# A change to a kernel

A Trainium2 kernel in raw Bass. Each change is traced through the code before it is run; then its result is given, and at the end why.

## The inputs

From the reference program:

~~~python
kernel_name = 'mk_early_fusion_d1_tok_img1024_r4_aae693'
~~~

The reference program's inputs, by name, type and shape:

~~~text
x: float32 [64, 3, 96, 96]
txt: float32 [64, 77, 256]
L0_tok_W: float32 [256, 768]
L0_tok_b: float32 [256]
L0_tok_cls_token: float32 [1, 1, 256]
L0_tok_pos_enc: float32 [1, 37, 256]
L0_attn_W_in: float32 [256, 1024]
L0_attn_conv_w: float32 [512, 4]
L0_attn_conv_b: float32 [512]
L0_attn_W_x: float32 [512, 48]
L0_attn_W_dt: float32 [16, 512]
L0_attn_b_dt: float32 [512]
L0_attn_A_log: float32 [512, 16]
L0_attn_D: float32 [512]
L0_attn_W_out: float32 [512, 256]
L0_ffn_index_b: int32 [512]
L0_ffn_index_t: int32 [512]
L0_ffn_sw1: float32 [128, 256]
L0_ffn_sb1: float32 [128]
L0_ffn_sw2: float32 [128, 256]
L0_ffn_sb2: float32 [128]
L0_ffn_sw3: float32 [256, 128]
L0_ffn_sb3: float32 [256]
L0_ffn_s_ln_g: float32 [128]
L0_ffn_s_ln_b: float32 [128]
L0_ffn_sg_w: float32 [1, 256]
L0_ffn_sg_b: float32 [1]
L0_ffn_eg_w: float32 [8, 256]
L0_ffn_eg_b: float32 [8]
L0_ffn_exp_bias: float32 [8]
L0_ffn_ew1: float32 [8, 128, 256]
L0_ffn_eb1: float32 [8, 128]
L0_ffn_ew2: float32 [8, 128, 256]
L0_ffn_eb2: float32 [8, 128]
L0_ffn_ew3: float32 [8, 256, 128]
L0_ffn_eb3: float32 [8, 256]
L0_ffn_sel_ln_g: float32 [128]
L0_ffn_sel_ln_b: float32 [128]
~~~

## The kernel

This version passes the check below. Parts that the changes do not touch are left out, as marked.

~~~python
from contextlib import ExitStack
import concourse.bass as bass
from concourse import mybir
ALU = mybir.AluOpType
ACT = mybir.ActivationFunctionType
AX = mybir.AxisListType
F32 = mybir.dt.float32
I32 = mybir.dt.int32
P = 128
EPS = 1e-5
BIG = 1e30
A_TOP = -1e-26
ON_POOL = (1, 3, 8, 10, 12, 14)
def fusion_kernel(nc, x_patches, txt_t, tok_w, tok_b, cls_t, pos_t, w_in, conv_w, conv_b, w_x, w_dt, b_dt,
                  a_log, d_skip, w_out, index_b, index_t, sw1, sb1, sw2, sb2, sw3, sb3, s_ln_g, s_ln_b,
                  gate_w, sg_b, eg_b, exp_bias, ew1, eb1, ew2, eb2, ew3, eb3, sel_ln_g, sel_ln_b, out):
    GROUPS, _, FK, IMG2 = x_patches.shape
    SEQ = 2
    IMG = IMG2 // SEQ
    TXT = txt_t.shape[-1]
    T = 1 + IMG + TXT
    TOK = SEQ * T
    DM = out.shape[2]
    DC = DM // P
    DI = d_skip.shape[0] * d_skip.shape[1]
    CH = DI // P
# ... lines 27 to 30 left out
    NS = NQ * NI
# ... lines 32 to 35 left out
    R = w_dt.shape[0]
    H = sw3.shape[0]
    BATCH = GROUPS * SEQ
    ROWS = BATCH * T
    XRING, SLOTS, HRING = 8, 2, 5
# ... lines 41 to 43 left out
    E = gate_w.shape[2] - 1
# ... lines 45 to 53 left out
    with ExitStack() as whole:
        def sem(name):
            return whole.enter_context(nc.semaphore(name))
        def sb_in(stack, name, shape, dt=F32):
            return stack.enter_context(nc.sbuf_tensor(name, shape, dt))
        psum = whole.enter_context(nc.psum_tensor("psum", [P, 8, 512], F32))
# ... lines 60 to 70 left out
        with ExitStack() as ctx:
            def sb(name, shape, dt=F32):
                return sb_in(ctx, name, shape, dt)
# ... lines 74 to 79 left out
            cb = sb("cb", [P, CH])
            conv_d = sb("conv_d", [P, CH, TAPS, P])
            wx = sb("wx", [P, CH, 2 * NS + R])
            wdt = sb("wdt", [64, DI])
            a_neg = sb("a_neg", [P, CH, J, NI])
            dsk = sb("dsk", [P, CH])
            skip_w = sb("skip_w", [P, CH, P])
            wout = sb("wout", [P, CH, DM])
# ... lines 88 to 102 left out
            h0 = sb("h0", [P, HRING, DC, TOK])
            xh = sb("xh", [P, 2, DC, TOK])
            sq = sb("sq", [P, DC, TOK])
            lnv = sb("lnv", [P, TOK])
# ... lines 107 to 114 stand in the diff
            bbc = sb("bbc", [P, 2, NI, TOK])
            cbc = sb("cbc", [P, 2, NI, TOK])
            delta4 = sb("delta4", [P, 2, J, 2, TOK])
            u4 = sb("u4", [P, 2, J, 2, TOK])
            xr = sb("xr", [P, XRING, J, TOK])
            y = sb("y", [P, 2, CH, TOK])
# ... lines 121 to 128 left out
            gate = sb("gate", [P, TOK])
            vv = sb("vv", [P, TOK])
            vsq = sb("vsq", [P, TOK])
# ... lines 132 to 169 left out
            at = in_u[:, 0:2 * E * H].rearrange("p (m e h) -> p m e h", m=2, e=E)
# ... lines 171 to 180 left out
            YB, AB, BB, CB = 4, 5, 6, 7
            def slot(k):
                lo = (k % SLOTS) * 1024
                return flat[:, lo:lo + UNIT]
# ... lines 185 to 190 stand in the diff
                return h2[:, g % 2]
            def gate_of(g):
                return {GROUPS - 2: sq[:, 0], GROUPS - 1: xh[:, 0, 0]}.get(g, gate[:])
            def vv_of(g):
                return {GROUPS - 2: sq[:, 1], GROUPS - 1: xh[:, 0, 1]}.get(g, vv[:])
            def ffn_free(e, g):
                if g == GROUPS - 2:
                    e.wait_ge(var_mm, GROUPS)
                elif g == GROUPS - 1:
# ... lines 200 to 202 left out
            def f12_ps(g):
                return psum[:, ffn_bank(g), 0:2 * TOK].rearrange("p (a t) -> p a t", a=2)
            def vc_ps(g):
                return psum[:, ffn_bank(g), 0:TOK]
            def vvar_ps(g):
                return psum[:, ffn_bank(g), TOK:2 * TOK]
            def f3_ps(g):
                return psum[0:T, ffn_bank(g), 0:SEQ * DM].rearrange("p (s d) -> p s d", s=SEQ)
            dbl_ps = psum[0:2 * NS + R, BB, 0:TOK]
            x2t_ps = psum[:, BB, 0:DC * TOK].rearrange("p (c s t) -> p c s t", c=DC, s=SEQ)
            tok_ps = psum[:, CB, 0:DC * 2 * IMG2].rearrange("p (c h t) -> p c h t", c=DC, h=2)
            var_ps = psum[:, CB, 0:TOK]
# ... lines 215 to 217 left out
            def conv_bank(half):
                return pair((CB, BB)[half])
            def z_bank(half):
                return pair((AB, CB)[half])
# ... lines 222 to 278 left out
            tok_mm = sem("tok_mm")
            img_done = sem("img_done")
# ... lines 281 to 285 left out
            rstd_done = sem("rstd_done")
            xh_done = sem("xh_done")
# ... lines 288 to 296 stand in the diff
            b_in = sem("b_in")
            c_in = sem("c_in")
# ... lines 299 to 307 left out
            u_done = sem("u_done")
# ... lines 309 to 335 left out
            rs3_done = sem("rs3_done")
            vn_done = sem("vn_done")
# ... lines 338 to 356 left out
            def need(e, semaphore, value):
                if not isinstance(value, int) or value > 0:
                    e.wait_ge(semaphore, value)
            def runs(g):
                return not isinstance(g, int) or 0 <= g < GROUPS
# ... lines 362 to 378 left out
            with nc.Block() as block:
                @block.sync
                def _(sp):
                    def load_patches(g):
                        sp.dma_start(xp[:, :, g % 2], x_patches[g]).then_inc(xp_in, 16)
# ... lines 384 to 413 left out
                    def rows_out(buf, p, lo, done):
                        for q in range(NQ):
                            rows = bc_scratch[p, lo + q * NI:lo + (q + 1) * NI].rearrange("n t -> (n t)")
                            sp.dma_start(buf[q * DQ:(q + 1) * DQ, p].rearrange("p n t -> p (n t)"),
                                         rows.partition_broadcast(DQ)).then_inc(done, 16)
                    def before_first():
# ... lines 420 to 423 left out
                        for half in range(2):
                            sp.wait_ge(delta_done, 1 + half)
                            keep_delta(0, half)
                            sp.wait_ge(u_done, 1 + half)
                            keep_u(0, half)
                            spread_delta(0, half)
                            spread_u(0, half)
                            if half == 0:
# ... lines 432 to 438 stand in the diff
                        sp.wait_ge(h2_ev, GROUPS)
                        sp.dma_start(h2_groups[GROUPS - 1], h2_of(GROUPS - 1)[0:T]).then_inc(h2_out, 16)
                        sp.wait_ge(o_done, GROUPS - 2)
                        sp.dma_start(out_groups[GROUPS - 3], ob[0:T]).then_inc(out_out, 16)
                    def body(i):
                        p = (i + 1) % 2
                        if i == -1:
# ... lines 446 to 458 stand in the diff
                            sp.wait_ge(bc_out, 16 * (i + 2))
                            rows_out(bbc, p, 0, b_in)
# ... lines 461 to 464 left out
                        if runs(i + 1):
# ... lines 466 to 468 left out
                            for half in range(2):
                                sp.wait_ge(u_done, 2 * i + 3 + half)
                                keep_u(i + 1, half)
                            spread_half(i + 1, 0)
                        if runs(i - 3):
                            need(sp, out_out, 16 * (i - 2))
                        if runs(i + 3):
                            need(sp, h2_mm, i - 1)
# ... lines 477 to 494 left out
                    for a in range(2):
                        for half in range(2):
                            sp.dma_start(delta_scratch[a, half].rearrange("j d x -> (j d) x"),
                                         delta[:, 2 * half:2 * half + 2].rearrange("p c t -> p (c t)")).then_inc(delta_out_s[half], 16)
# ... lines 499 to 503 left out
                    def expert_biases():
                        sp.wait_ge(conv_mm, 2 * GROUPS)
# ... lines 506 to 516 left out
                def _(pe):
                    def project(p, bank, at):
                        for c in range(2):
                            for k in range(DC):
                                mm = pe.matmul(bank[:, c], win[:, k, at + c * P:at + (c + 1) * P], xh[:, p, k],
# ... lines 522 to 529 stand in the diff
                        for c in range(DC):
                            for k in range(FK):
                                mm = pe.matmul(tok_ps[:, c, g % 2:g % 2 + count].rearrange("p h t -> p (h t)"), tokw[:, k, c * P:(c + 1) * P],
                                               xp[:, k, g % 2:g % 2 + count].rearrange("p h t -> p (h t)"),
# ... lines 534 to 544 stand in the diff
                                mm = pe.matmul(pair(CB)[:, c], (cent_d if c == k else neg_mean)[:], h0[:, g % HRING, k],
                                               start=(k == 0), stop=(k == DC - 1))
                        mm.then_inc(cent_mm, 1)
                    def var(g):
                        pe.wait_ge(sq_done, g + 1)
                        for k in range(DC):
                            mm = pe.matmul(var_ps, mean_w[:], sq[:, k], start=(k == 0), stop=(k == DC - 1))
                        mm.then_inc(var_mm, 1)
                    def proj_x(g, p, half):
                        if half == 0:
                            pe.wait_ge(xh_done, g + 1)
                        elif runs(g - 4):
                            pe.wait_ge(x2t_ev, g - 3)
                        else:
                            need(pe, delta_done, 2 * g)
                        project(p, x_bank(half), 2 * half * P).then_inc(xi_mm, 1)
                    def convolve(g, half):
                        pe.wait_ge(xi_ev, 2 * g + 1 + half)
                        for c in range(2):
                            at = 2 * half + c
                            for t in range(TAPS):
                                mm = pe.matmul(conv_bank(half)[:, c].rearrange("p (s t) -> p s t", s=SEQ), conv_d[:, at, t],
                                               xi[:, at, :, t:t + T], start=(t == 0), stop=(t == TAPS - 1))
# ... lines 568 to 576 stand in the diff
                            pe.wait_ge(h2_ev, g - 1)
                        else:
                            pe.wait_ge(delta_done, 2 * g + 1)
                        project(p, z_bank(half), (CH + 2 * half) * P).then_inc(z_mm, 1)
# ... lines 581 to 596 stand in the diff
                                               dbl[32:33 + R, :], start=True, stop=True)
                            mm.then_inc(dt_mm, 1)
                    def reduce_states(i, k):
                        c, n = k // NI, k % NI
                        y_ps = pair(YB)[:, c % 2]
# ... lines 602 to 608 stand in the diff
                                           start=False, stop=(n == NI - 1))
                        mm.then_inc(red_mm, 1)
                    def out_proj(g):
                        pe.wait_ge(y_done, CH // 2 * (g + 1))
                        if runs(g + 2):
                            pe.wait_ge(delta_done, 2 * g + 5)
                        elif runs(g + 1):
# ... lines 616 to 618 left out
                        for s in range(SEQ):
# ... lines 620 to 622 left out
                            for c in range(CH):
                                mm = pe.matmul(h2_ps[:, s], y[:, g % 2, c, s * T:(s + 1) * T], wout[:, c],
                                               start=False, stop=(c == CH - 1))
                        mm.then_inc(h2_mm, 1)
                    def h2_turn(g):
# ... lines 628 to 632 left out
                        for k in range(DC):
                            for s in range(SEQ):
                                mm = pe.transpose(x2t_ps[:, k, s], h2n[0:T, s, k * P:(k + 1) * P], ident[0:T, 0:T])
                        mm.then_inc(x2t_mm, 1)
                    def ffn_in(g):
# ... lines 638 to 643 left out
                        for a in range(2):
                            for k in range(DC):
                                mm = pe.matmul(f12_ps(g)[:, a], w12[:, k, a * H:(a + 1) * H], x2t[:, k].rearrange("p s t -> p (s t)"),
                                               start=(k == 0), stop=(k == DC - 1))
                        mm.then_inc(f12_mm, 1)
# ... lines 649 to 655 stand in the diff
                    def v_var(g):
                        pe.wait_ge(vsq_done, g + 1)
                        pe.matmul(vvar_ps(g), mean_w[:], vsq[:], start=True, stop=True).then_inc(vvar_mm, 1)
                    def ffn_out(g):
                        if not isinstance(g, int) or g == 0:
                            pe.wait_ge(bias_in, 16 * 2 * SEQ)
                        elif g == GROUPS - 1:
                            pe.wait_ge(bias_in, 16 * 3 * SEQ)
                        pe.wait_ge(vn_done, g + 1)
                        for s in range(SEQ):
                            pe.matmul(f3_ps(g)[:, s], plus[0:T + 1], h2_of(g)[0:T + 1, s], start=True, stop=False)
                            mm = pe.matmul(f3_ps(g)[:, s], vv_of(g)[:, s * T:(s + 1) * T], w3[:], start=False, stop=True)
                        mm.then_inc(f3_mm, 1)
# ... lines 669 to 675 stand in the diff
                    def before_first():
                        proj_bcdt(0, 0)
                        proj_delta(0)
                        tokens(1, 1)
# ... lines 680 to 695 left out
                    def body(i):
# ... lines 697 to 701 left out
                        for k in range(UNITS):
                            if i == GROUPS - 1 and k == 13:
                                bias_rows()
                            if runs(i):
# ... lines 706 to 713 stand in the diff
                                center(i + 2)
                            if k == 3 and runs(i - 3):
# ... lines 716 to 770 left out
                    def turn_rows(m):
# ... lines 772 to 774 left out
                        for k in range(DC):
                            mm = pe.transpose(psum[:, YB, k * P:(k + 1) * P], xm[:, m, k * P:(k + 1) * P], ident[:])
                        mm.then_inc(xmt_mm, 1)
                    def gates(m):
# ... lines 779 to 781 left out
                        for k in range(DC):
                            mm = pe.matmul(psum[:, CB, m * (1 + E):(m + 1) * (1 + E)], xmt[:, k, m], gw[:, k],
                                           start=(k == 0), stop=(k == DC - 1))
                        mm.then_inc(gate_mm, 1)
                    def hidden(m, j):
# ... lines 787 to 793 left out
                        for half in range(2):
                            for k in range(DC):
                                mm = pe.matmul(psum[:, 2 * j + half, :], xmt[:, k, m],
# ... lines 797 to 799 left out
                    def turn_hot():
                        pe.wait_ge(gate_step, GATE_STEPS)
                        for m in range(MT):
                            mm = pe.transpose(psum[0:E, CB, m * P:(m + 1) * P], hot[:, m], ident[:])
                        mm.then_inc(hot_mm, 1)
                    def turn_out(m):
# ... lines 806 to 810 left out
                        for x in range(E):
                            mm = pe.transpose(psum[:, 4 + x // 4, (x % 4) * P:(x % 4 + 1) * P], a1[:, m, x], ident[:])
                        mm.then_inc(zt_mm, 1)
                    def expert_out(m):
# ... lines 815 to 820 left out
                        for x in range(E):
                            mm = pe.matmul(psum[:, BB + m % 2, 0:DM], zt[:, m % 2, x], e3[:, x], start=False, stop=(x == E - 1))
# ... lines 823 to 853 left out
                def _(act):
                    def exps(i, p, k):
# ... lines 856 to 862 left out
                        if back in ON_POOL:
                            need(act, scan_done, v - SLOTS + 1)
                        else:
                            need(act, c_dve, N_DVE * step + ON_DVE.index(back) + 1)
                        for j in range(J):
                            ins = nc.scalar.activation(slot(k)[:, j * TOK:(j + 1) * TOK], delta4[:, c // 2, j, c % 2], ACT.Exp,
                                                       scale=a_neg[:, c, j, n:n + 1])
                        ins.then_inc(exp_done, 1)
                    def center_out(g, p):
                        act.wait_ge(cent_mm, g + 1)
                        need(act, z_mm, 2 * g - 2)
                        nc.scalar.activation(xh[:, p], pair(CB), ACT.Copy).then_inc(cent_done, 1)
                    def square(g):
                        nc.scalar.activation(sq[:], pair(CB), ACT.Square).then_inc(sq_done, 1)
                    def rstd_out(g):
                        act.wait_ge(var_mm, g + 1)
                        nc.scalar.activation(lnv[:], var_ps, ACT.Ln, bias=eps[:, 0:1]).then_inc(lnv_done, 1)
                        act.wait_ge(lnv_done, g + 1)
                        nc.scalar.activation(rstd_ps, lnv[:], ACT.Exp, scale=-0.5).then_inc(rstd_done, 1)
                    def x_out(g, half):
                        act.wait_ge(xi_mm, 2 * g + 1 + half)
# ... lines 884 to 900 stand in the diff
                        nc.scalar.activation(dbl[0:2 * NS + R, :], dbl_ps, ACT.Copy).then_inc(dbl_ev, 1)
                    def softplus_abs(g):
                        act.wait_ge(dt_mm, 2 * g + 2)
                        need(act, delta_done, 2 * g)
                        nc.scalar.activation(in_banks(soft), dt_banks, ACT.Abs).then_inc(abs_done, 2)
                    def softplus_exp(g):
                        act.wait_ge(abs_done, 2 * g + 2)
                        nc.scalar.activation(soft[:], soft[:], ACT.Exp, scale=-1.0).then_inc(spe_done, 1)
                    def softplus_ln(g):
                        act.wait_ge(spe_done, g + 1)
                        nc.scalar.activation(soft[:], soft[:], ACT.Ln, bias=1.0).then_inc(spl_done, 1)
                    def h2_copy(g):
                        act.wait_ge(h2_mm, g + 1)
                        need(act, h2_out, 16 * g)
                        if g < GROUPS - 1:
                            need(act, f3_mm, g - 1)
                        else:
                            act.wait_ge(delta_done, 2 * GROUPS)
                        nc.scalar.activation(h2_of(g)[0:T], h2_ps, ACT.Copy).then_inc(h2_ev, 1)
                    def ln2_rstd(g):
                        act.wait_ge(mv2_done, g + 1)
                        nc.scalar.activation(lv2[0:T], mv2[0:T, :, 1], ACT.Ln, bias=eps[0:T, 0:1]).then_inc(lv2_done, 1)
                        act.wait_ge(lv2_done, g + 1)
                        nc.scalar.activation(rs2[0:T], lv2[0:T], ACT.Exp, scale=-0.5).then_inc(rs2_done, 1)
                    def h2_scale(g):
                        act.wait_ge(rs2_done, g + 1)
                        need(act, x2t_mm, g)
                        for s in range(SEQ):
                            ins = nc.scalar.activation(h2n[0:T, s], h2_of(g)[0:T, s], ACT.Copy, scale=rs2[0:T, s:s + 1])
                        ins.then_inc(h2n_done, 1)
                    def x2t_copy(g):
                        act.wait_ge(x2t_mm, g + 1)
                        nc.scalar.activation(x2t[:], x2t_ps, ACT.Copy).then_inc(x2t_ev, 1)
                    def ffn_sigmoid(g):
                        act.wait_ge(f12_mm, g + 1)
                        if g < GROUPS - 2:
                            need(act, vn_done, g)
                        else:
                            ffn_free(act, g)
                        nc.scalar.activation(gate_of(g), f12_ps(g)[:, 0], ACT.Exp, scale=-1.0, bias=neg_b1[:, 0:1]).then_inc(fe_done, 1)
                        act.wait_ge(fe_done, g + 1)
                        nc.scalar.activation(gate_of(g), gate_of(g), ACT.Ln, bias=1.0).then_inc(fl_done, 1)
                        act.wait_ge(fl_done, g + 1)
                        nc.scalar.activation(gate_of(g), gate_of(g), ACT.Exp, scale=-1.0).then_inc(fs_done, 1)
                    def v_square(g):
                        act.wait_ge(vc_mm, g + 1)
                        nc.scalar.activation(vsq[:], vc_ps(g), ACT.Square).then_inc(vsq_done, 1)
                    def ln3_rstd(g):
# ... lines 949 to 966 stand in the diff
                        window(-1, 1)
# ... lines 968 to 972 left out
                        square(1)
# ... lines 974 to 979 stand in the diff
                        h2_copy(GROUPS - 1)
# ... lines 981 to 984 left out
                    def body(i):
# ... lines 986 to 989 left out
                            return after_last()
# ... lines 991 to 998 stand in the diff
                                ln3_rstd(i - 3)
# ... lines 1000 to 1023 left out
                                x_out(i + 2, 0)
                            if k == 9 and runs(i - 2):
                                x2t_copy(i - 2)
                            if k == 13 and runs(i + 2):
                                x_out(i + 2, 1)
                    def first():
                        act.preload_act_table_set("natural_log_exp_and_others")
                        act.wait_ge(const_pool, CONST_POOL)
                        center_out(0, 0)
                        square(0)
# ... lines 1034 to 1037 left out
                        nc.scalar.activation(a_neg[:], a_neg[:], ACT.Exp).then_inc(const_act, 1)
# ... lines 1039 to 1051 left out
                    def expert_rstd(m):
                        act.wait_ge(lnm, 2 * m + 2)
                        nc.scalar.activation(mlv[:, m:m + 1], mmv[:, m, 1:2], ACT.Ln, bias=eps[:, 0:1]).then_inc(mlv_done, 1)
                        act.wait_ge(mlv_done, m + 1)
                        nc.scalar.activation(mrs[:, m:m + 1], mlv[:, m:m + 1], ACT.Exp, scale=-0.5).then_inc(mrs_done, 1)
                    def rows_copy(m):
                        act.wait_ge(xmt_mm, m + 1)
                        nc.scalar.activation(xmt[:, :, m], psum[:, YB, 0:DC * P].rearrange("p (k t) -> p k t", k=DC),
                                             ACT.Copy).then_inc(xmt_ev, 1)
                    def affine(m):
                        act.wait_ge(hot_rs, 4 * m + 4)
                        for x in range(E):
                            ins = nc.scalar.activation(a1[:, m, x], a1[:, m, x], ACT.Identity,
                                                       bias=ebs[:, m, x:x + 1], scale=ers[:, m, x:x + 1])
                        ins.then_inc(zn_done, 1)
# ... lines 1067 to 1098 left out
                    nc.scalar.activation(sc[:], sc[:], ACT.Exp, scale=-1.0).then_inc(gate_act, 1)
                    act.wait_ge(gate_step, GATE_STEPS - 3)
                    nc.scalar.activation(wts[:], two[:], ACT.Exp).then_inc(gate_act, 1)
                    gate_silu(0)
                    act.wait_ge(hot_mm, 1)
                    nc.scalar.activation(hot_t.rearrange("p m t -> p (m t)"), psum[0:E, CB, :], ACT.Copy).then_inc(hot_ev, 1)
# ... lines 1105 to 1115 left out
                def _(dve):
                    def scan(i, k):
# ... lines 1118 to 1121 left out
                        nc.vector.tensor_tensor_scan(x if k in ON_POOL else slot(k), slot(k), x, 0.0,
                                                     ALU.mult, ALU.add).then_inc(scan_done, 1)
                    def times_c(i, p, k):
# ... lines 1125 to 1129 left out
                        nc.vector.tensor_tensor(xr[:, k % XRING], slot(k).rearrange("p (j t) -> p j t", j=J),
                                                cbc[:, p, k % NI].unsqueeze(1).to_broadcast([P, J, TOK]),
                                                ALU.mult).then_inc(c_dve, 1)
# ... lines 1133 to 1139 stand in the diff
                        nc.vector.tensor_tensor(
                            h0[:, g % HRING].rearrange("p c (s t) -> p c s t", s=SEQ)[:, :, :, 1:1 + IMG],
                            tok_ps[:, :, g % 2].rearrange("p c (s t) -> p c s t", s=SEQ),
                            pos[:, :, 1:].unsqueeze(2).to_broadcast([P, DC, SEQ, IMG]), ALU.add).then_inc(img_done, 1)
                    def normalize(g, p):
                        dve.wait_ge(rstd_done, g + 1)
                        dve.wait_ge(cent_done, g + 1)
                        nc.vector.tensor_tensor(xh[:, p], xh[:, p], rstd_ps.unsqueeze(1).to_broadcast([P, DC, TOK]),
                                                ALU.mult).then_inc(xh_done, 1)
                    def first_delta(half):
                        lo, hi = 2 * half, 2 * half + 2
                        dve.wait_ge(spl_done, 1)
                        dve.wait_ge(delta_out_s[half], 32)
                        nc.vector.scalar_tensor_tensor(out=delta[:, lo:hi], in0=dt_bank(half), scalar=0.0, in1=soft[:, lo:hi],
# ... lines 1154 to 1161 stand in the diff
                        for half in range(2):
                            dve.wait_ge(delta_out_s[half], 16 * (g + 2))
                        nc.vector.scalar_tensor_tensor(out=in_banks(delta), in0=dt_banks, scalar=0.0, in1=in_banks(soft),
                                                       op0=ALU.max, op1=ALU.add).then_inc(delta_done, 2)
                    def ln2_stats(g):
                        dve.wait_ge(h2_ev, g + 1)
                        for s in range(SEQ):
                            ins = nc.vector.bn_stats(st2[0:T, s], h2_of(g)[0:T, s])
                        ins.then_inc(st2_done, 1)
                    def ln2_ready(g):
                        dve.wait_ge(st2_done, g + 1)
                        need(dve, lv2_done, g)
                    def ln2_moments(g):
                        for s in range(SEQ):
                            ins = nc.vector.bn_aggr(mv2[0:T, s], st2[0:T, s])
                        ins.then_inc(mv2_done, 1)
                    def ffn_gate(g):
                        dve.wait_ge(fs_done, g + 1)
                        nc.vector.scalar_tensor_tensor(out=gate_of(g), in0=f12_ps(g)[:, 0], scalar=b1[:, 0:1], in1=gate_of(g),
                                                       op0=ALU.add, op1=ALU.mult).then_inc(gate_done, 1)
                        dve.wait_ge(gate_done, g + 1)
                        if g < GROUPS - 2:
                            need(dve, f3_mm, g)
                        else:
                            ffn_free(dve, g)
                        nc.vector.scalar_tensor_tensor(out=vv_of(g), in0=f12_ps(g)[:, 1], scalar=b2[:, 0:1], in1=gate_of(g),
# ... lines 1188 to 1194 stand in the diff
                        image_tokens(1)
                        means_out()
# ... lines 1197 to 1207 left out
                    def body(i):
# ... lines 1209 to 1214 left out
                        for k in range(UNITS):
                            if k == 1 and runs(i - 2):
# ... lines 1217 to 1225 stand in the diff
                                normalize(i + 2, p)
                            if k == 7 and runs(i + 1):
# ... lines 1228 to 1241 left out
                    def index(ins):
                        count[0] += 1
                        ins.then_inc(idx_step, 1)
# ... lines 1245 to 1375 left out
                    def stats(m):
                        dve.wait_ge(ev_done, m + 1)
                        for x in range(E):
                            ins = nc.vector.bn_stats(est[:, m, x], a1[:, m, x])
                        ins.then_inc(est_step, 1)
                        dve.wait_ge(est_step, 3 * m + 1)
                        for x in range(E):
                            ins = nc.vector.bn_aggr(emv[:, m, x], est[:, m, x])
# ... lines 1384 to 1389 left out
                    def combine(m):
                        dve.wait_ge(part_done, m + 1)
                        dve.wait_ge(e3_mm, m + 1)
                        nc.vector.scalar_tensor_tensor(out=res[:, m], in0=psum[:, BB + m % 2, 0:DM], scalar=wts[:, m, 1:2], in1=og[:, m],
                                                       op0=ALU.mult, op1=ALU.add).then_inc(res_done, 1)
# ... lines 1395 to 1409 left out
                def _(pool):
                    def dbu(i, p, k):
# ... lines 1412 to 1419 left out
                        need(pool, red_mm, v - XRING + 1)
                        nc.gpsimd.tensor_tensor(xr[:, k % XRING], u4[:, c // 2, :, c % 2],
                                                bbc[:, p, n].unsqueeze(1).to_broadcast([P, J, TOK]),
                                                ALU.mult).then_inc(dbu_done, 1)
                    def times_c(i, p, k):
# ... lines 1425 to 1427 left out
                        nc.gpsimd.tensor_tensor(xr[:, k % XRING], xr[:, k % XRING],
                                                cbc[:, p, k % NI].unsqueeze(1).to_broadcast([P, J, TOK]),
                                                ALU.mult).then_inc(c_pool, 1)
                    def u_out(g, p):
# ... lines 1432 to 1442 stand in the diff
                        nc.gpsimd.memset(selb_e[:], 0.0).then_inc(pool_c, 1)
                        pool.wait_ge(pool_c, 3)
# ... lines 1445 to 1448 left out
                    def body(i):
# ... lines 1450 to 1453 left out
                        for k in range(UNITS):
# ... lines 1455 to 1459 left out
                            elif runs(i + 1):
# ... lines 1461 to 1466 left out
                    nc.gpsimd.memset(delta[:], BIG).then_inc(const_pool, 1)
# ... lines 1468 to 1516 left out
def kernel(**inputs):
# ... lines 1518 to 1525 left out
    PATCH, SEQ = 16, 2
    S = HW // PATCH
    G = B // SEQ
    DM = a["tok_W"].shape[0]
    R = a["attn_W_dt"].shape[0]
    E, H, _ = a["ffn_ew1"].shape
# ... lines 1532 to 1536 left out
    NS = a["attn_A_log"].shape[1]
# ... lines 1538 to 1557 left out
    T = 1 + S * S + a["txt"].shape[1]
# ... lines 1559 to 1562 left out
~~~

## The check

Each version is built for the chip and then run in the instruction-level simulator with its race detector on. The run must end, and the outputs must be finite and agree with the reference within bounds. A version can fail by a data race, a semaphore race, a deadlock, NaN or inf, wrong values, a read of memory that it has not written, or a refusal by the build. The simulator fills memory that was never written with NaN and refuses most reads of bytes that still belong to an earlier tile.

## Change 1, to the kernel above

~~~diff
--- before.py
+++ after.py
@@ -107,8 +107,7 @@
             eps = sb("eps", [P, SEQ])
             xi = sb("xi", [P, CH, SEQ, PAD + T])
             soft = sb("soft", [P, CH, TOK])
-            xs = sb("xs", [P, 2, CH, TOK])
-            sz = sb("sz", [P, 2, CH, TOK])
+            xz = sb("xz", [P, 2, 2 * CH, TOK])
             dbl = sb("dbl", [64, TOK])
             delta = sb("delta", [P, CH, TOK])
             u = sb("u", [P, CH, TOK])
@@ -185,6 +184,10 @@
             def pair(bank):
                 return psum[:, bank, 0:2 * TOK].rearrange("p (c t) -> p c t", c=2)
             h2_ps = psum[0:T, AB, 0:SEQ * DM].rearrange("p (s d) -> p s d", s=SEQ)
+            def xs(p):
+                return xz[:, 1 - p, 0:CH]
+            def sz(p):
+                return xz[:, p, CH:]
             def h2_of(g):
                 if g == GROUPS - 1:
                     return soft[:].rearrange("p c t -> p (c t)")[:, 0:SEQ * DM].rearrange("p (s d) -> p s d", s=SEQ)
@@ -288,9 +291,10 @@
             xi_mm = sem("xi_mm")
             xi_ev = sem("xi_ev")
             conv_mm = sem("conv_mm")
-            xs_done = sem("xs_done")
+            xc_ev = sem("xc_ev")
+            silu_done = sem("silu_done")
             z_mm = sem("z_mm")
-            sz_done = sem("sz_done")
+            zc_ev = sem("zc_ev")
             dbl_mm = sem("dbl_mm")
             dbl_ev = sem("dbl_ev")
             bc_out = sem("bc_out")
@@ -432,7 +436,6 @@
                                 rows_out(cbc, 0, NS, c_in)
                         sp.wait_ge(tok_mm, 2)
                         load_patches(2)
-                        load_patches(3)
                         sp.wait_ge(cent_mm, 2)
                         load_text(2)
                     def after_last():
@@ -446,13 +449,9 @@
                             return before_first()
                         if i == GROUPS:
                             return after_last()
-                        if i == -2:
-                            sp.wait_ge(tok_mm, 1)
-                            load_patches(1)
-                        elif i % 2 == 1 and runs(i + 3):
+                        if runs(i + 3):
                             sp.wait_ge(tok_mm, i + 3)
                             load_patches(i + 3)
-                            load_patches(i + 4)
                         if runs(i + 1):
                             sp.wait_ge(dbl_ev, i + 2)
                             sp.dma_start(bc_scratch[p], dbl[0:2 * NS, :]).then_inc(bc_out, 16)
@@ -522,8 +521,8 @@
                                                start=(k == 0), stop=(k == DC - 1))
                         return mm
                     def bank_c(g):
-                        need(pe, xs_done, 2 * g)
-                        need(pe, sz_done, 2 * (g - 1))
+                        need(pe, xc_ev, 2 * g - 1)
+                        need(pe, zc_ev, 2 * (g - 1))
                     def tokens(g, count):
                         pe.wait_ge(xp_in, 16 * (g + count))
                         bank_c(g)
@@ -534,11 +533,7 @@
                                                start=(k == 0), stop=(k == FK - 1))
                         mm.then_inc(tok_mm, count)
                     def center(g):
-                        if g >= 2 and g % 2 == 0:
-                            pe.wait_ge(img_done, g + 2)
-                        else:
-                            pe.wait_ge(img_done, g + 1)
-                            bank_c(g)
+                        pe.wait_ge(img_done, g + 1)
                         pe.wait_ge(txt_in, 16 * SEQ * (g + 1))
                         for c in range(DC):
                             for k in range(DC):
@@ -568,9 +563,9 @@
                         mm.then_inc(conv_mm, 1)
                     def proj_z(g, p, half):
                         if half == 1 and runs(g + 1):
-                            pe.wait_ge(xs_done, 2 * g + 3)
+                            pe.wait_ge(xc_ev, 2 * g + 3)
                         elif half == 1:
-                            pe.wait_ge(sz_done, 2 * g)
+                            pe.wait_ge(zc_ev, 2 * g)
                         elif runs(g - 3):
                             pe.wait_ge(v_done, g - 2)
                         elif runs(g - 2):
@@ -581,16 +576,16 @@
                     def proj_bcdt(g, p):
                         if isinstance(g, int) and g == 0:
                             pe.wait_ge(const_in, CONST_IN)
-                        pe.wait_ge(xs_done, 2 * g + 2)
+                        pe.wait_ge(silu_done, g + 1)
                         for c in range(CH):
-                            mm = pe.matmul(dbl_ps, wx[:, c], xs[:, p, c], start=(c == 0), stop=(c == CH - 1))
+                            mm = pe.matmul(dbl_ps, wx[:, c], xs(p)[:, c], start=(c == 0), stop=(c == CH - 1))
                         mm.then_inc(dbl_mm, 1)
                     def proj_delta(g):
                         pe.wait_ge(dbl_ev, g + 1)
                         if runs(g - 4):
                             pe.wait_ge(o_done, g - 3)
                         else:
-                            need(pe, sz_done, 2 * g - 1)
+                            need(pe, zc_ev, 2 * g - 1)
                         for half in range(2):
                             for c in range(2):
                                 mm = pe.matmul(dt_bank(half)[:, c], wdt[32:33 + R, (2 * half + c) * P:(2 * half + c + 1) * P],
@@ -602,7 +597,7 @@
                         if k % (2 * NI) == 0:
                             need(pe, y_done, CH // 2 * i + c // 2)
                         if n == 0:
-                            pe.matmul(y_ps, skip_w[:, c], xs[:, i % 2, c], start=True, stop=False)
+                            pe.matmul(y_ps, skip_w[:, c], xs(i % 2)[:, c], start=True, stop=False)
                         product_done(pe, i, k)
                         for j in range(J):
                             mm = pe.matmul(y_ps[j * DQ:(j + 1) * DQ], fold[:], xr[:, k % XRING, j],
@@ -649,7 +644,7 @@
                     def v_center(g):
                         pe.wait_ge(v_done, g + 1)
                         if runs(g + 3):
-                            pe.wait_ge(sz_done, 2 * g + 7)
+                            pe.wait_ge(zc_ev, 2 * g + 7)
                         elif g == GROUPS - 3:
                             pe.wait_ge(h2_ev, GROUPS)
                         pe.matmul(vc_ps(g), cent_h[:], vv_of(g), start=True, stop=True).then_inc(vc_mm, 1)
@@ -669,7 +664,7 @@
                     def bias_rows():
                         pe.wait_ge(ew_in, EW_IN)
                         pe.wait_ge(pool_c, 4)
-                        pe.wait_ge(sz_done, 2 * GROUPS)
+                        pe.wait_ge(zc_ev, 2 * GROUPS)
                         for x in range(E):
                             mm = pe.matmul(psum[0:E, CB, 0:DM], selb_e[:, x], e3[:, x], start=(x == 0), stop=(x == E - 1))
                         mm.then_inc(eb3_mm, 1)
@@ -706,8 +701,8 @@
                                 reduce_states(i, k)
                             if k == 0 and runs(i - 3):
                                 v_center(i - 3)
-                            if k == 0 and i % 2 == 0 and runs(i + 2):
-                                tokens(i + 2, 2)
+                            if k == 0 and runs(i + 2):
+                                tokens(i + 2, 1)
                             if k == 1 and runs(i + 1):
                                 proj_bcdt(i + 1, 1 - p)
                             if k == 2 and runs(i + 2):
@@ -884,17 +879,17 @@
                         need(act, conv_mm, 2 * g - 1 + half)
                         nc.scalar.activation(xi[:, 2 * half:2 * half + 2, :, PAD:],
                                              x_bank(half).rearrange("p c (s t) -> p c s t", s=SEQ), ACT.Copy).then_inc(xi_ev, 1)
-                    def x_silu(g, p, half):
+                    def x_copy(g, p, half):
                         act.wait_ge(conv_mm, 2 * g + 1 + half)
                         need(act, red_mm, UNITS * (g - 2) + (2 * half + 1) * NI + 1)
                         for c in range(2):
                             at = 2 * half + c
-                            ins = nc.scalar.activation(xs[:, p, at], conv_bank(half)[:, c], ACT.Silu, bias=cb[:, at:at + 1])
-                        ins.then_inc(xs_done, 1)
-                    def z_silu(g, p, half):
+                            ins = nc.scalar.activation(xs(p)[:, at], conv_bank(half)[:, c], ACT.Identity, bias=cb[:, at:at + 1])
+                        ins.then_inc(xc_ev, 1)
+                    def z_copy(g, p, half):
                         act.wait_ge(z_mm, 2 * g + 1 + half)
                         need(act, y_done, CH // 2 * (g - 2) + half + 1)
-                        nc.scalar.activation(sz[:, p, 2 * half:2 * half + 2], z_bank(half), ACT.Silu).then_inc(sz_done, 1)
+                        nc.scalar.activation(sz(p)[:, 2 * half:2 * half + 2], z_bank(half), ACT.Copy).then_inc(zc_ev, 1)
                     def dbl_copy(g):
                         act.wait_ge(dbl_mm, g + 1)
                         need(act, bc_out, 16 * g)
@@ -949,18 +944,27 @@
                         act.wait_ge(vvar_mm, g + 1)
                         nc.scalar.activation(vsq[:], vvar_ps(g), ACT.Ln, bias=eps[:, 0:1], scale=DM / H).then_inc(lv3_done, 1)
                         act.wait_ge(lv3_done, g + 1)
-                        nc.scalar.activation(gate_of(g), vsq[:], ACT.Exp, scale=-0.5).then_inc(rs3_done, 1)
+                        nc.scalar.activation(vvar_ps(g), vsq[:], ACT.Exp, scale=-0.5).then_inc(rs3_done, 1)
                     def out_copy(g):
                         act.wait_ge(f3_mm, g + 1)
                         need(act, out_out, 16 * g)
                         nc.scalar.activation(ob[0:T], f3_ps(g), ACT.Copy).then_inc(o_done, 1)
                     def window(i, p):
-                        if runs(i + 1):
-                            x_silu(i + 1, 1 - p, 0)
-                            x_silu(i + 1, 1 - p, 1)
-                        if runs(i):
-                            z_silu(i, p, 0)
-                            z_silu(i, p, 1)
+                        act.preload_act_table_set("silu_and_others")
+                        if i == -1:
+                            act.wait_ge(conv_mm, 2)
+                            for c in range(CH):
+                                ins = nc.scalar.activation(xs(0)[:, c], conv_bank(c // 2)[:, c % 2], ACT.Silu, bias=cb[:, c:c + 1])
+                                if c % 2:
+                                    ins.then_inc(xc_ev, 1)
+                            act.wait_ge(xc_ev, 2)
+                        else:
+                            act.wait_ge(zc_ev, 2 * (i + 1))
+                            lo = 0 if runs(i + 1) else CH
+                            if runs(i + 1):
+                                act.wait_ge(xc_ev, 2 * (i + 2))
+                            both = xz[:, p, lo:].rearrange("p c t -> p (c t)")
+                            nc.scalar.activation(both, both, ACT.Silu).then_inc(silu_done, 1)
                         act.preload_act_table_set("natural_log_exp_and_others")
                     WINDOW = 1
                     def before_first():
@@ -974,6 +978,10 @@
                         rstd_out(1)
                         x_out(1, 0)
                         x_out(1, 1)
+                        x_copy(1, 1, 0)
+                        z_copy(0, 0, 0)
+                        x_copy(1, 1, 1)
+                        z_copy(0, 0, 1)
                     def after_last():
                         ln2_rstd(GROUPS - 2)
                         h2_scale(GROUPS - 2)
@@ -991,8 +999,16 @@
                         for k in range(UNITS):
                             if runs(i):
                                 exps(i, p, k)
+                            if k == 0 and runs(i + 1) and i > 0:
+                                x_copy(i + 1, 1 - p, 1)
                             if k == WINDOW:
                                 window(i, p)
+                            if k == 10 and runs(i + 2):
+                                x_copy(i + 2, p, 0)
+                            if k == 14 and runs(i + 1):
+                                z_copy(i + 1, 1 - p, 0)
+                            if k == 15 and runs(i + 1):
+                                z_copy(i + 1, 1 - p, 1)
                             if k == 2 and runs(i - 3):
                                 v_square(i - 3)
                             if k == 5 and runs(i - 3):
@@ -1133,7 +1149,7 @@
                     def y_out(g, p, half):
                         dve.wait_ge(red_mm, UNITS * g + 2 * NI * (half + 1))
                         need(dve, h2_mm, g - 1)
-                        nc.vector.tensor_tensor(y[:, p, 2 * half:2 * half + 2], pair(YB), sz[:, p, 2 * half:2 * half + 2],
+                        nc.vector.tensor_tensor(y[:, p, 2 * half:2 * half + 2], pair(YB), sz(p)[:, 2 * half:2 * half + 2],
                                                 ALU.mult).then_inc(y_done, 1)
                     def image_tokens(g):
                         dve.wait_ge(tok_mm, g + 1)
@@ -1154,8 +1170,8 @@
                                                        op0=ALU.max, op1=ALU.add).then_inc(delta_done, 1)
                         if half == 0:
                             dve.wait_ge(delta_done, 1)
-                            dve.wait_ge(xs_done, 2)
-                            nc.vector.tensor_tensor(u[:, lo:hi], delta[:, lo:hi], xs[:, 0, lo:hi], ALU.mult).then_inc(u_done, 1)
+                            dve.wait_ge(silu_done, 1)
+                            nc.vector.tensor_tensor(u[:, lo:hi], delta[:, lo:hi], xs(0)[:, lo:hi], ALU.mult).then_inc(u_done, 1)
                     def delta_out(g):
                         dve.wait_ge(spl_done, g + 1)
                         need(dve, u_done, 2 * g)
@@ -1188,7 +1204,7 @@
                                                        op0=ALU.add, op1=ALU.mult).then_inc(v_done, 1)
                     def v_norm(g):
                         dve.wait_ge(rs3_done, g + 1)
-                        nc.vector.tensor_tensor(vv_of(g), vv_of(g), gate_of(g), ALU.mult).then_inc(vn_done, 1)
+                        nc.vector.tensor_tensor(vv_of(g), vv_of(g), vvar_ps(g), ALU.mult).then_inc(vn_done, 1)
                     def before_first():
                         for half in range(2):
                             first_delta(half)
@@ -1217,9 +1233,8 @@
                                 ln2_ready(i - 2)
                             if runs(i):
                                 scan(i, k)
-                            if k == 3 and i % 2 == 0 and runs(i + 2):
+                            if k == 3 and runs(i + 2):
                                 image_tokens(i + 2)
-                                image_tokens(i + 3)
                             if k == 1 and runs(i - 1):
                                 y_out(i - 1, q, 1)
                             if k == 9 and runs(i + 2):
@@ -1432,11 +1447,11 @@
                         pool.wait_ge(delta_done, 2 * g + 2)
                         if g == 0:
                             pool.wait_ge(u_done, 1)
-                            nc.gpsimd.tensor_tensor(u[:, 2:], delta[:, 2:], xs[:, p, 2:], ALU.mult).then_inc(u_done, 1)
+                            nc.gpsimd.tensor_tensor(u[:, 2:], delta[:, 2:], xs(p)[:, 2:], ALU.mult).then_inc(u_done, 1)
                             return
                         for half in range(2):
                             need(pool, u_out_s[half], 16 * g)
-                        nc.gpsimd.tensor_tensor(u[:], delta[:], xs[:, p], ALU.mult).then_inc(u_done, 2)
+                        nc.gpsimd.tensor_tensor(u[:], delta[:], xs(p), ALU.mult).then_inc(u_done, 2)
                     def expert_constants():
                         nc.gpsimd.memset(half_neg[:], -0.5).then_inc(pool_c, 1)
                         nc.gpsimd.iota(prio_i[:], [[-1, E]], base=E, channel_multiplier=0).then_inc(pool_c, 1)
~~~

### Trace

1. The hunks in order.
- Buffers: `xs` and `sz`, each [P, 2, CH, TOK], become one `xz` [P, 2, 2*CH, TOK]. The bytes are the same.
- Helpers: `xs(p)` = `xz[:, 1 - p, 0:CH]` and `sz(p)` = `xz[:, p, CH:]`.
- Semaphores: `xs_done` and `sz_done` go. `xc_ev`, `silu_done` and `zc_ev` come.
- SP: patches load one group at a time, `load_patches(i + 3)` after `tok_mm >= i + 3`.
- PE `bank_c`, `center`, `tokens`: bank CB waits are now on `xc_ev` and `zc_ev`, one group per call.
- PE `proj_z`, `proj_delta`, `v_center`, `bias_rows`: waits renamed. `proj_bcdt` waits on `silu_done`.
- PE `reduce_states`: reads `xs(i % 2)`.
- ACT: `x_copy` and `z_copy` evacuate PSUM without Silu, and `window` applies Silu in place. `ln3_rstd` writes `vvar_ps`. Copies are added in `before_first` and `body`.
- DVE and Pool: `sz(p)`, `xs(p)`, `silu_done` and `vvar_ps` operands, and one `image_tokens` per trip.

2. Does the joined layout name the right bytes? For `window(i, p)` with i = 0, p = 0, x of group 1 has parity 1, so `xs(1)` = `xz[:, 0, 0:CH]`. z of group 0 is `sz(0)` = `xz[:, 0, CH:]`. `both = xz[:, p, lo:]` covers exactly these two. For `window(-1, 1)`, `xs(0)` = `xz[:, 1, 0:CH]`, and group 0 readers use `xs(0)`. The naming holds.

3. Do the patches survive single loading? Trip -2 waits `tok_mm >= 1` and loads group 1. `before_first` waits `tok_mm >= 2` and loads group 2 into half 0, whose group 0 reader finished at `tok_mm` 1. Trip 0 waits 3 and loads group 3 into half 1, read by `tokens(1, 1)`. Each load is issued after the previous load's consumer, so `xp_in >= 16 * (g + count)` is met only by completed loads. This closes on `sp.wait_ge(tok_mm, i + 3)`.

4. Bank CB: `tok_ps`, `cent` and `var_ps` of group g follow conv half 0 of g-1 (`conv_bank(0)` is CB). Its evacuation is `xc_ev` number 2(g-1)+1 = 2g-1, which is what `bank_c` needs. z half 1 of g-2 is also CB, and its evacuation is `zc_ev` number 2(g-1). For `tokens(1, 1)` the need is `xc_ev >= 1`, given by c = 1 in the first window. `center` dropped `bank_c`, but `img_done >= g + 1` implies `tok_mm` of that group, which already passed `bank_c`. This closes.

5. Now the new semaphore `silu_done`. Waits: `proj_bcdt` has `pe.wait_ge(silu_done, g + 1)`, and `first_delta(0)` has `dve.wait_ge(silu_done, 1)`. Increments: the only one is in the `else` arm of `window`: `nc.scalar.activation(both, both, ACT.Silu).then_inc(silu_done, 1)`. The arm `i == -1` increments only `xc_ev`, at c = 1 and c = 3, then runs `act.wait_ge(xc_ev, 2)` and leaves. The following `act.preload_act_table_set(...)` carries no increment. The name is new, so no unchanged line can increment it.

6. Is the count perhaps shifted by one, with another window serving group 0? `proj_bcdt(0, 0)` needs `silu_done >= 1`. `window(-1, 1)` leaves it at 0. `window(0, 0)` would raise it to 1, and that window treats x of group 1. So the first increment comes from body(0), k = 1 on ACT. Whether it can be reached while PE waits must be followed.

7. PE `before_first` begins `proj_bcdt(0, 0)`, `proj_delta(0)`, `tokens(1, 1)`. PE takes its waits in program order, so `tokens(1, 1)` stands behind `silu_done >= 1`. On ACT, `window(0, 0)` first waits `act.wait_ge(zc_ev, 2 * (i + 1))`, that is `zc_ev >= 2`, and then `xc_ev >= 4`. `zc_ev` 2 needs both z copies of group 0, and the second waits `z_mm >= 2`. That is `proj_z(0, 0, 1)`, which waits `xc_ev >= 2*0 + 3 = 3`.

8. `xc_ev` 3 is `x_copy(1, 1, 0)`, which waits `conv_mm >= 3`. `convolve(1, 0)` waits `xi_ev >= 3`, from `x_out(1, 0)`, which waits `xi_mm >= 3`. `proj_x(1, ., 0)` waits `xh_done >= 2`. `normalize(1)` needs `rstd_done` and `cent_done` of group 1, hence `center(1)`, which waits `img_done >= 2`. `image_tokens(1)` waits `tok_mm >= 2`, and that is raised by `tokens(1, 1)`, behind the blocked PE wait. The cycle is: PE on `silu_done` 1, ACT `window(0)` on `zc_ev` and `xc_ev`, these on group 1's conv, and that on PE `tokens(1, 1)`.

9. Could unprinted PE lines put `tokens` of group 1 before `proj_bcdt(0, 0)`? The printed `before_first` issues `tokens(1, 1)` third. ACT also issues `x_copy(1, 1, 0)` in `before_first`, ahead of `window(0, 0)`. The Trainium skill (TensorE page) lets only LDWEIGHTS move ahead of in-flight matmuls, and matmuls stay in program order, so the wait on PE cannot be bypassed.

10. Remaining places. `vvar_ps(g)` written by ScalarE is fp32 and legal under the PSUM page. `v_norm` then has one PSUM input and one SBUF input, and waits `rs3_done >= g + 1`. ACT reads `vsq` there, so input and output differ. `x_copy(i + 2, p, 0)` at k = 10 writes `xs(p)` = `xz[:, 1 - p, 0:CH]`, last used by group i. Its wait `red_mm >= UNITS*i + NI + 1` covers the skip matmuls of c = 0 and c = 1. The u read of group i was earlier than its scans. These places come after the stall.

11. Could a race be seen before the stall? Up to `proj_bcdt(0, 0)`, the altered accesses are the first Silu reading CB and BB after `conv_mm >= 2`, the writes to fresh `xz`, and the patch load of group 1 after `tok_mm >= 1`. Each has its wait. `z_copy(0, 0, 0)` is behind `x_copy(1, 1, 0)` on ACT and is never reached.

12. Weighing: the missing increment for group 0 stops PE at its first `proj_bcdt` on every schedule. DVE's `first_delta(0)` needs the same value. Even past that point every later `silu_done` value would be one short: `proj_bcdt(1)` needs 2 while `window(0)` supplies 1. The forecast is a deadlock in the prologue.

Verdict before the run: it deadlocks (chance of passing: 3 in 100).

### Result

The version deadlocked.

~~~text
DeadlockException: Deadlock detected!
simulate(): machine quiescent with 38 timeline(s) still parked — deadlock:
  Core 0: PE waits for ACT, ACT waits for PE.
  Core 0: PE is stuck at I-2012 (Matmult, kernel.py:581): silu_done (Sem162) is 0 and must be >= 1. ACT I-8446 (Activation, kernel.py:967) would add 1, but comes 30 instructions after I-8402, where ACT is stuck; 31 more instructions would add to it.
  Core 0: ACT is stuck
~~~

## Trying a fix

Step 5 found it: PE I-2012 in `proj_bcdt` needs `silu_done` (Sem162) at 1 and it is 0, since the `i == -1` arm never increments it; ACT I-8446 comes too late. That arm has to supply the count after all of `xs(0)`, leaving two counts of `xc_ev`.

~~~diff
--- before.py
+++ after.py
@@ -955,8 +955,9 @@
                             act.wait_ge(conv_mm, 2)
                             for c in range(CH):
-                                ins = nc.scalar.activation(xs(0)[:, c], conv_bank(c // 2)[:, c % 2], ACT.Silu, bias=cb[:, c:c + 1])
+                                ins = nc.scalar.activation(xs(0)[:, c], conv_bank(c // 2)[:, c % 2], ACT.Identity, bias=cb[:, c:c + 1])
                                 if c % 2:
                                     ins.then_inc(xc_ev, 1)
                             act.wait_ge(xc_ev, 2)
+                            nc.scalar.activation(xs(0), xs(0), ACT.Silu).then_inc(silu_done, 1)
                         else:
                             act.wait_ge(zc_ev, 2 * (i + 1))
~~~

The first window now evacuates group 0 with two `xc_ev` counts, then applies Silu in place and raises `silu_done` to 1. `window(0, 0)` supplies 2 for `proj_bcdt(1)`, and so on. No buffer grows. The remaining risk is a later wait or race, never reached before, in the new placement of the copies or in `vvar_ps`. The printed waits for those places agree with their counts, so a pass is likely. Chance of passing: 86 in 100.

The patched version deadlocked.

~~~text
DeadlockException: Deadlock detected!
simulate(): machine quiescent with 41 timeline(s) still parked — deadlock:
  Core 0: ACT waits for PE, PE waits for ACT.
  Core 0: ACT is stuck at I-8514 (EventSemaphore, just before kernel.py:887): conv_mm (Sem160) is 4 and must be >= 5.
~~~

### A second try, on top of the first

The run shows the first fault gone: ACT passed `window(0, 0)`, and another fault that the first hid now shows. ACT I-8514 wants `conv_mm` (Sem160) at 5 and it is 4. That is `x_copy(2, 0, 0)`, placed by change 1 at k = 10 of body 0. `convolve(2, 0)` needs `xi_ev` 5 from `x_out(2, 0)`, likely placed later on ACT, and PE may need later `exps` to reach it. The message names no PE wait. Before the change these evacuations came in the next trip's window, after every `exps` of the trip. A repair must put the copies behind `x_out` and `exps`. `z_copy` at k = 14, before `exps` 15, runs the same risk, so all three go to the end of k = 15.

~~~diff
--- before.py
+++ after.py
@@ -1005,10 +1005,4 @@
                             if k == WINDOW:
                                 window(i, p)
-                            if k == 10 and runs(i + 2):
-                                x_copy(i + 2, p, 0)
-                            if k == 14 and runs(i + 1):
-                                z_copy(i + 1, 1 - p, 0)
-                            if k == 15 and runs(i + 1):
-                                z_copy(i + 1, 1 - p, 1)
                             if k == 2 and runs(i - 3):
                                 v_square(i - 3)
@@ -1044,4 +1038,9 @@
                             if k == 13 and runs(i + 2):
                                 x_out(i + 2, 1)
+                            if k == 15 and runs(i + 2):
+                                x_copy(i + 2, p, 0)
+                            if k == 15 and runs(i + 1):
+                                z_copy(i + 1, 1 - p, 0)
+                                z_copy(i + 1, 1 - p, 1)
                     def first():
                         act.preload_act_table_set("natural_log_exp_and_others")
~~~

At the end of k = 15 both `x_out` calls and all sixteen `exps` of the trip are issued, so PE can reach the convolution and both z projections. The x copy still precedes z half 1, whose projection waits on it, and all come before the next window. Semaphore totals do not change. The risk is an unprinted PE order around the trip's end, or a race in `vvar_ps` that neither run has reached. Chance of passing: 80 in 100.

The patched version passed the check.

The run confirms both repairs together; the patched version was not run on a chip. The three moves were not tested singly, and the need to move `z_copy` rests, as does the blocking order, on left-out PE and ACT lines. That a repair "must" put the copies behind the `exps` too is not shown; the `z_copy` at k = 15 already stood behind `exps` 15. "All sixteen `exps`" takes the unprinted `UNITS` to be 16. The patch cures the stall and keeps the joined buffer and Silu. It gives up the spread of the three copies over the trip and adds a Silu pass for group 0.

## Why change 1 failed

The rule comes from the code: a wait in the prologue needs an increment that can be issued before anything depending on that wait. Before the change, each `x_silu` wrote and counted its half in `xs_done`, in the first window as in every other, so group 0 had its count.

The second rule is the same one in the steady state. An engine takes its waits in program order, so it must not wait for a result before it has issued what that result depends on. `x_copy(i + 2, p, 0)` waits for a convolution fed by `x_out(i + 2, 0)`, and blocks all ACT work behind it. Before the change the Silu that read this bank stood in the next trip's window, behind both `x_out` calls. Which left-out line closes the cycle is not shown; likely it is `x_out` itself or a later `exps`.

A chip would hang too (not run): the semaphore never reaches 1.

The trace in hindsight. Step 5 found the missing increment, and steps 6 and 7 placed the first increment in `window(0, 0)`, which the first message bears out.

Step 1 says that `window` applies Silu in place. That holds for the `else` arm only: the `i == -1` arm reads the convolution banks and writes `xs(0)`.

Step 8 is false in one link: "ACT `window(0)` on `zc_ev` and `xc_ev`". The trace's own step 11 has `z_copy(0, 0, 0)` never reached, so ACT stops ahead of that window, which is not a waiting member of the cycle. The dependency chain through `tokens(1, 1)` still holds.

Step 10's "The u read of group i was earlier than its scans" rests on unprinted placement. That step checked the copy at k = 10 for overwriting and not for progress, and the trace never followed those at k = 14 and 15. The first try's run stalled at the copy at k = 10. The patched version moves all three, so whether the places at k = 14 and 15 would stall is not settled.

To carry over. When one semaphore is split into several, list for each new one the increment that serves the first group, and check any special prologue arm for it before the first wait on another engine. When a wait is moved earlier in an engine's stream, check that nothing behind it on that engine feeds it.
